# A change to a kernel

A Trainium2 kernel in Tile. Each change is traced through the code before it is run; then its result is given, and at the end why.

## The inputs

From the reference program:

~~~python
kernel_name = 'mk_xattn_ffn_d1_seqx_r8_18c863'
~~~

The reference program's inputs, by name, type and shape:

~~~text
x: float32 [8, 128, 512]
ctx_4096: float32 [8, 128, 512]
mask_1x1xSxS2_bk0: bool [1, 1, 128, 128]
L0_xattn_Wq: float32 [512, 4096]
L0_xattn_Wk: float32 [512, 1024]
L0_xattn_Wv: float32 [512, 1024]
L0_xattn_Wo: float32 [4096, 512]
L0_ffn_w1: float32 [1376, 512]
L0_ffn_w2: float32 [1376, 512]
L0_ffn_w3: float32 [512, 1376]
~~~

## The kernel

This version passes the check below.

~~~python
import math
from contextlib import ExitStack
import numpy as np
import concourse.bass as bass
import concourse.tile as tile
from concourse import mybir
from concourse.masks import make_identity
from concourse._compat import with_exitstack
F32 = mybir.dt.float32
F32R = mybir.dt.float32r
BF16 = mybir.dt.bfloat16
I32 = mybir.dt.int32
U8 = mybir.dt.uint8
AF = mybir.ActivationFunctionType
ALU = mybir.AluOpType
AX = mybir.AxisListType
P = 128
B, T, D = 8, 128, 512
NH, NKV, HD = 32, 8, 128
G = NH // NKV
H = 1376
KT = D // P
NHT = (H + P - 1) // P
EPS = 1e-5
ATTN_MULT = 0.08838834764831845
CAP = 30.0
BLK = 64
NF4 = np.array(
    [-1.0, -0.6961928009986877, -0.5250730514526367, -0.39491748809814453,
     -0.28444138169288635, -0.18477343022823334, -0.09105003625154495, 0.0,
     0.07958029955625534, 0.16093020141124725, 0.24611230194568634,
     0.33791524171829224, 0.44070982933044434, 0.5626170039176941,
     0.7229568362236023, 1.0], dtype=np.float32)
BOUNDS = (NF4[:-1] + NF4[1:]) * np.float32(0.5)
BIG = 2.0 ** 100
NEG = [i for i in range(15) if NF4[i] < 0]
POS = [i for i in range(15) if NF4[i + 1] > 0]
def tables():
    e = np.arange(0, HD, 2, dtype=np.float32)
    inv = (np.float32(1.0) / np.float32(10000.0) ** (e / np.float32(HD))).astype(np.float32)
    phase = np.arange(T, dtype=np.float32)[:, None] * inv[None, :]
    phase = np.tile(phase, (1, 2)).T
    cos, sin = np.cos(phase).astype(np.float32), np.sin(phase).astype(np.float32)
    sgn = sin.copy()
    sgn[:HD // 2] *= -1
    bias = np.array([np.nextafter(BOUNDS[i], np.float32(np.inf)) if i in NEG else -BOUNDS[i]
                     for i in range(15)] + [0], dtype=np.float32) * np.float32(BIG)
    return (np.ascontiguousarray(np.stack([cos, sgn])),
            np.ascontiguousarray(np.broadcast_to(bias, (P, 16))))
@with_exitstack
def block_kernel(ctx: ExitStack, tc: tile.TileContext, x, ctxt, mask, wq, wk, wv, wo, w1, w2, w3,
                 rope_tab, nf_bias, out):
    nc = tc.nc
    V, S, Q, E = nc.vector, nc.scalar, nc.gpsimd, nc.tensor
    cp = ctx.enter_context(tc.tile_pool(name="const", bufs=1))
    dram = ctx.enter_context(tc.tile_pool(name="dram", bufs=1, space=bass.MemoryType.DRAM))
    ps = ctx.enter_context(tc.tile_pool(name="ps", bufs=2, space=bass.MemoryType.PSUM))
    tp = ctx.enter_context(tc.tile_pool(name="tp", bufs=2))
    nf = ctx.enter_context(tc.tile_pool(name="nf", bufs=2))
    def bank(tag, name):
        return ps.tile([P, 512], F32, tag=tag, name=name, bufs=2 if tag in ("q", "tr") else 1)
    w12t_d = dram.tile([NHT, 2, P, 2, KT, P], F32, name="w12t_d")
    kr_d = dram.tile([NKV, 2, P, 512], F32, name="kr_d")
    v_d = dram.tile([NKV, P, B, HD], F32, name="v_d")
    dq3_d = dram.tile([P, 4 * H], F32, name="dq3_d")
    ident = cp.tile([P, P], F32, name="ident")
    make_identity(nc, ident)
    tab = cp.tile([P, 2, T], F32, name="tab")
    bias = cp.tile([P, 16], F32, name="bias")
    acc = [cp.tile([P, D], F32, name=f"acc{b}") for b in range(B)]
    def rsqrt(v, y, n, name):
        i = tp.tile([P, n], I32, tag="rs_i", name=f"i_{name}")
        t = tp.tile([P, n], F32, tag="rs_t", name=f"t_{name}")
        V.tensor_single_scalar(i, v.bitcast(I32), 1, op=ALU.logical_shift_right)
        V.tensor_scalar(y.bitcast(I32), i, -1.0, float(0x5F3759DF), ALU.mult, ALU.add)
        for _ in range(4):
            V.tensor_tensor(t, y, y, ALU.mult)
            V.scalar_tensor_tensor(t, t, -0.5, v, ALU.mult, ALU.mult)
            V.scalar_tensor_tensor(y, t, 1.5, y, ALU.add, ALU.mult)
    class LayerNorm:
        def __init__(self, bs, name):
            self.bs, self.name = list(bs), name
            n = len(self.bs)
            self.mv = tp.tile([P, n, 2], F32, tag="ln_mv", name=f"mv_{name}")
            self.y = tp.tile([P, n], F32, tag="ln_y", name=f"y_{name}")
            v = tp.tile([P, n], F32, tag="ln_v", name=f"v_{name}")
            for i, b in enumerate(self.bs):
                st = tp.tile([P, 6], F32, tag="ln_st", name=f"st_{name}_{b}")
                V.bn_stats(st, acc[b])
                V.bn_aggr(self.mv[:, i], st)
            V.tensor_single_scalar(v, self.mv[:, :, 1], EPS, op=ALU.add)
            rsqrt(v, self.y, n, name)
        def rows(self, b):
            i = self.bs.index(b)
            xn = tp.tile([P, D], F32, tag="t2", name=f"xn_{self.name}_{b}")
            V.tensor_scalar(xn, acc[b], self.mv[:, i, 0:1], self.y[:, i:i + 1], ALU.subtract, ALU.mult)
            return xn
    def split(hi, lo, src, engine):
        S.copy(hi, src)
        engine.tensor_tensor(lo, src, hi, ALU.subtract)
    def transposed(hi, lo, src, name, tag="tr"):
        pt = bank(tag, f"pt_{name}")
        for k in range(KT):
            E.transpose(pt[:, k * P:(k + 1) * P], src[:, k * P:(k + 1) * P], ident)
        split(hi, lo, pt.rearrange("p (k t) -> p k t", k=KT), V)
    def product(out, pairs):
        n = len(pairs)
        for i, ((ah, al), (bh, bl)) in enumerate(pairs):
            E.matmul(out, ah, bl, start=i == 0, stop=False)
            E.matmul(out, ah, bh, start=False, stop=False)
            E.matmul(out, al, bh, start=False, stop=i == n - 1)
    class Unit:
        def __init__(self, i):
            self.i, self.h, self.u = i, i if i < NHT else None, i - NHT
            self.n = 1024 if i < NHT else min(1024, 4 * H - self.u * 1024)
            self.nb = self.n // BLK
        def load(self):
            w = self.w = nf.tile([P, 1024], F32, tag="nf_w", name=f"w_{self.i}", bufs=3)[:, :self.n]
            if self.h is None:
                lo = self.u * 1024
                nc.sync.dma_start(w, w3.rearrange("(p e) h -> p (e h)", e=4)[:, lo:lo + self.n])
                return
            rows = slice(self.h * P, min(H, self.h * P + P))
            n = rows.stop - rows.start
            if n < P:
                Q.memset(w, 0.0)
            for j, src in enumerate((w1, w2)):
                nc.sync.dma_start(w[:n, j * D:(j + 1) * D], src[rows])
        def blocks(self, ap):
            return ap.rearrange("p (b k) -> p b k", k=BLK)
        def each(self, ap):
            return ap.unsqueeze(2).to_broadcast([P, self.nb, BLK])
        def scale(self):
            self.a = nf.tile([P, 16], F32, tag="nf_a", name=f"na_{self.i}")[:, :self.nb]
            r = self.r = nf.tile([P, 16], F32, tag="nf_r", name=f"nr_{self.i}")[:, :self.nb]
            V.tensor_reduce(self.a, self.blocks(self.w), AX.X, ALU.max, apply_absolute_value=True)
            V.tensor_single_scalar(r, self.a, 2.0 ** -126, op=ALU.max)
            V.reciprocal(r, r)
        def normalize(self):
            w = self.blocks(self.w)
            Q.tensor_tensor(w, w, self.each(self.r), ALU.mult)
        def bound(self, i):
            m = nf.tile([P, 1024], BF16, tag="nf_m", name=f"nm_{self.i}_{i}", bufs=3)[:, :self.n]
            up = i in POS
            S.activation(m, self.w, AF.Relu, bias=bias[:, i:i + 1], scale=BIG if up else -BIG)
            step = float(NF4[i + 1] - NF4[i])
            if i == NEG[-1]:
                self.c = nf.tile([P, 1024], F32, tag="nf_c", name=f"nc_{self.i}")[:, :self.n]
                V.tensor_single_scalar(self.c, m, step, op=ALU.min)
            else:
                V.scalar_tensor_tensor(self.c, m, step, self.c, ALU.min,
                                       ALU.subtract if i == POS[0] else ALU.add)
        def finish(self):
            Q.tensor_tensor(self.blocks(self.w), self.blocks(self.c), self.each(self.a), ALU.mult)
        def store(self, j, pool):
            if self.h is None:
                if j == 0:
                    lo = self.u * 1024
                    nc.sync.dma_start(dq3_d[:, lo:lo + self.n], self.w)
                return
            t = pool.tile([P, 2, KT, P], F32R, tag="nf_t", name=f"dqt_{self.h}_{j}")
            transposed(t[:, 0], t[:, 1], self.w[:, j * D:(j + 1) * D], f"h{self.h}_{j}")
            nc.sync.dma_start(w12t_d[self.h, j], t.bitcast(F32))
    units = [Unit(i) for i in range(NHT + 6)]
    def quantize(ids, pool):
        for i in ids:
            u = units[i]
            for k, b in enumerate(NEG[::-1] + POS):
                u.bound(b)
                if k in (5, 8) and i > 0 and i != ids[0]:
                    units[i - 1].store(k // 8, pool)
                if k == 9 and i + 2 < len(units):
                    units[i + 2].load()
                if i + 1 < len(units):
                    if k == 10:
                        units[i + 1].scale()
                    if k == 11:
                        units[i + 1].normalize()
                yield
            u.finish()
        yield
        for j in range(2):
            u.store(j, pool)
            yield
    def pump(stream, n):
        for _ in range(n):
            if next(stream, stream) is stream:
                return
    with ExitStack() as c1:
        a1 = c1.enter_context(tc.tile_pool(name="a1", bufs=1))
        wp = c1.enter_context(tc.tile_pool(name="wp", bufs=2))
        stream = quantize(range(NHT + 2), wp)
        xT = [a1.tile([P, KT, B * T], F32R, name=f"xT_{i}") for i in range(2)]
        cosq = a1.tile([P, T], F32, name="cosq")
        sgnq = a1.tile([P, T], F32, name="sgnq")
        mt = a1.tile([P, T], F32, name="mt")
        qr = {}
        def stage(src, shape, name):
            raw = wp.tile([P, 512], F32, tag="raw", name=f"raw_{name}", bufs=4)
            if len(shape) == 3:
                raw = raw.rearrange("p (k n) -> p k n", k=shape[1])
            nc.sync.dma_start(raw, src)
            return raw
        def columns(w, h, name):
            raw = stage(w[h], [P, KT, HD], name)
            t = wp.tile([P, 2, KT, HD], F32R, tag="wq", name=name, bufs=5)
            return t, lambda: split(t[:, 0], t[:, 1], raw, Q)
        def rope(dst, src, cos, sgn, name):
            hd = HD // 2
            every = lambda ap: ap.unsqueeze(1).to_broadcast([P, 4, T])
            src4 = src.rearrange("p (b t) -> p b t", t=T)
            c = tp.tile([P, 4, T], F32, tag="t1", name=f"rc_{name}")
            s = tp.tile([P, 4, T], F32, tag="t2", name=f"rs_{name}")
            S.copy(s[:hd], src4[hd:])
            S.copy(s[hd:], src4[:hd])
            V.tensor_tensor(c, src4, every(cos), ALU.mult)
            Q.tensor_tensor(s, s, every(sgn), ALU.mult)
            return lambda: V.tensor_tensor(dst, c, s, ALU.add)
        wqt, todo = {}, {}
        def load_q(kv, g):
            wqt[kv, g], todo["q", kv, g] = columns(wq, kv * G + g, f"wq_{kv}_{g}")
        def q_proj(u, g):
            kv, half = divmod(u, 2)
            if g == 0:
                qr[u] = a1.tile([P, 4, G, T], F32, tag="qr", name=f"qr_{u}", bufs=2)
            pq = bank("q", f"pq_{u}_{g}")
            w = wqt[kv, g]
            cols = slice(half * 512, half * 512 + 512)
            product(pq, [((w[:, 0, k], w[:, 1, k]), (xT[0][:, k, cols], xT[1][:, k, cols])) for k in range(KT)])
            return rope(qr[u][:, :, g, :], pq, cosq, sgnq, f"q{u}_{g}")
        with ExitStack() as c3:
            kv1 = c3.enter_context(tc.tile_pool(name="kv1", bufs=2))
            cT = [kv1.tile([P, KT, B * T], F32R, name=f"cT_{i}", bufs=1) for i in range(2)]
            wkt, wvt = {}, {}
            def load_c(half):
                cols = slice(half * 512, half * 512 + 512)
                for k in range(KT):
                    raw = stage(ctxt[k * P:(k + 1) * P, cols], [P, 512], f"c_{half}_{k}")
                    split(cT[0][:, k, cols], cT[1][:, k, cols], raw, V)
            def load_v(j):
                t = wvt[j] = kv1.tile([P, 2, KT, 512], F32R, tag="wv", name=f"wv_{j}", bufs=1)
                for k in range(KT):
                    raw = stage(wv[k * P:(k + 1) * P, j * 512:(j + 1) * 512], [P, 512], f"wv_{j}_{k}")
                    split(t[:, 0, k], t[:, 1, k], raw, Q)
            def k_proj(kv, half):
                cols = slice(half * 512, half * 512 + 512)
                pk = bank("q", f"pk_{kv}_{half}")
                w = wkt[kv]
                product(pk, [((w[:, 0, k], w[:, 1, k]), (cT[0][:, k, cols], cT[1][:, k, cols])) for k in range(KT)])
                kr = kv1.tile([P, 512], F32, tag="kr", name=f"kr_{kv}_{half}")
                rope(kr.rearrange("p (b t) -> p b t", t=T), pk, tab[:, 0], tab[:, 1], f"k{kv}_{half}")()
                nc.sync.dma_start(kr_d[kv, half], kr)
            def v_proj(j, b):
                own = slice(b * T, b * T + T)
                pv = bank("tr", f"pvp_{j}_{b}")
                w = wvt[j]
                product(pv, [((cT[0][:, k, own], cT[1][:, k, own]), (w[:, 0, k], w[:, 1, k])) for k in range(KT)])
                v = kv1.tile([P, 4, HD], F32, tag="v", name=f"v_{j}_{b}")
                S.copy(v, pv.rearrange("p (a d) -> p a d", a=4))
                nc.sync.dma_start(v_d[4 * j:4 * j + 4, :, b, :].rearrange("a p d -> p a d"), v)
            def load_k(kv):
                wkt[kv], later = columns(wk, kv, f"wk_{kv}")
                later()
            load_k(0)
            load_c(0)
            nc.sync.dma_start(tab, rope_tab.rearrange("c d t -> d c t"))
            load_c(1)
            units[0].load()
            nc.sync.dma_start(bias, nf_bias)
            load_v(0)
            units[1].load()
            load_k(1)
            mk8 = a1.tile([P, T], U8, name="mk8")
            nc.sync.dma_start(mk8, mask)
            for b in range(B):
                nc.sync.dma_start(acc[b], x[b])
            units[0].scale()
            units[0].normalize()
            vs = [[0, 1], [2, 3], [4, 5], [6, 7], [], [8, 9, 10], [11, 12, 13], [14, 15]]
            for kv in range(NKV):
                for half in range(2):
                    k_proj(kv, half)
                    pump(stream, 2)
                if 0 < kv and kv + 1 < NKV:
                    load_k(kv + 1)
                for n in vs[kv]:
                    v_proj(*divmod(n, B))
                    pump(stream, 1)
                if kv == 0:
                    mf = a1.tile([P, T], F32, name="mf")
                    V.tensor_copy(mf, mk8)
                    ones = a1.tile([P, P], F32, name="ones")
                    Q.memset(ones, 1.0)
                    pm = bank("s", "pm")
                    E.transpose(pm[:, :T], mf, ident)
                    V.tensor_copy(mt, pm[:, :T])
                    pa = bank("s", "pa")
                    E.matmul(pa[:, :T], ones, mt, start=True, stop=True)
                    some = a1.tile([P, T], F32, name="some")
                    V.tensor_single_scalar(some, pa[:, :T], 1.0, op=ALU.min)
                    V.tensor_tensor(cosq, tab[:, 0], some, ALU.mult)
                    V.tensor_tensor(sgnq, tab[:, 1], some, ALU.mult)
                    V.tensor_scalar(some, some, -1.0, 1.0, ALU.mult, ALU.add)
                    V.tensor_tensor(mt, mt, some, ALU.max)
                if kv == 1:
                    ln = LayerNorm(range(B), "x")
                if 2 <= kv < 6:
                    for b in (2 * kv - 4, 2 * kv - 3):
                        transposed(*(t[:, :, b * T:(b + 1) * T] for t in xT), ln.rows(b), f"x{b}", "s")
                if kv == 3:
                    load_v(1)
                if kv >= 5:
                    for g in ([0], [1], [2, 3])[kv - 5]:
                        load_q(0, g)
                        todo["q", 0, g]()
            for g in range(G):
                q_proj(0, g)()
                pump(stream, 1)
        at = c1.enter_context(tc.tile_pool(name="at", bufs=2))
        wot, krt, vt, em, aT, ad = {}, {}, {}, {}, {}, {}
        def load_o(kv, g):
            h = kv * G + g
            raw = stage(wo[h * HD:(h + 1) * HD], [P, D], f"wo_{kv}_{g}")
            t = wot[kv, g] = at.tile([P, 2, D], F32R, tag="wo", name=f"wo_{kv}_{g}", bufs=8)
            todo["o", kv, g] = lambda: split(t[:, 0], t[:, 1], raw, Q)
        def load_kv(kv):
            for half in range(2):
                krt[kv, half] = at.tile([P, 512], F32, tag="kr", name=f"krt_{kv}_{half}", bufs=4)
                nc.sync.dma_start(krt[kv, half], kr_d[kv, half])
            vt[kv] = at.tile([P, B, HD + 1], F32, tag="v", name=f"vt_{kv}")
            nc.sync.dma_start(vt[kv][:, :, :HD], v_d[kv])
            Q.memset(vt[kv][:, :, HD:], 1.0)
        def where(i):
            u, bb = divmod(i, 4)
            return u, u // 2, (u % 2) * 4 + bb, bb
        def scores(i):
            u, kv, b, bb = where(i)
            pl = bank("s", f"pl_{i}")
            E.matmul(pl, krt[kv, u % 2][:, bb * T:(bb + 1) * T], qr[u][:, bb].rearrange("p g t -> p (g t)"),
                     start=True, stop=True)
            th = at.tile([P, 512], F32, tag="th", name=f"th_{i}", bufs=3)
            S.activation(th, pl, AF.Tanh, scale=ATTN_MULT / CAP)
            S.activation(th, th, AF.Exp, scale=CAP)
            em[i] = th.rearrange("p (g t) -> p g t", g=G)
            Q.tensor_tensor(em[i], em[i], mt.unsqueeze(1).to_broadcast([P, G, T]), ALU.mult)
        def values(i):
            u, kv, b, bb = where(i)
            ad[i] = at.tile([P, G, HD], F32, tag="ad", name=f"ad_{i}")
            pv = ps.tile([P, G, 256], F32, tag="pv", name=f"pv_{i}", bufs=1)
            for g in range(G):
                E.matmul(pv[:, g, :HD + 1], em[i][:, g], vt[kv][:, b], start=True, stop=True)
            rs = tp.tile([P, G], F32, tag="rs", name=f"rs_{i}")
            V.reciprocal(rs.unsqueeze(2), pv[:, :, HD:HD + 1])
            V.tensor_tensor(ad[i], pv[:, :, :HD], rs.unsqueeze(2).to_broadcast([P, G, HD]), ALU.mult)
        def turn(i):
            aT[i] = at.tile([P, 2, G, T], F32R, tag="aT", name=f"aT_{i}")
            transposed(aT[i][:, 0], aT[i][:, 1], ad[i].rearrange("p g d -> p (g d)"), f"a{i}")
        def project(i):
            u, kv, b, bb = where(i)
            po = bank("wo", f"po_{i}")
            product(po, [((aT[i][:, 0, g], aT[i][:, 1, g]), (wot[kv, g][:, 0], wot[kv, g][:, 1]))
                         for g in range(G)])
            V.tensor_tensor(acc[b], acc[b], po, ALU.add)
        load_kv(0)
        for g in range(G):
            load_o(0, g)
            todo["o", 0, g]()
        N = 2 * NKV * 4
        for i in range(N + 3):
            u, kv, b, bb = where(i)
            s8 = i % 8
            more = i < N and kv + 1 < NKV
            if more:
                if s8 == 0:
                    load_kv(kv + 1)
                if s8 < 4:
                    load_q(kv + 1, s8)
                else:
                    load_o(kv + 1, s8 - 4)
            if 0 <= i - 3:
                project(i - 3)
            if 0 <= i - 2 < N:
                turn(i - 2)
            pump(stream, 1)
            added = q_proj(u + 1, bb) if i < N and u + 1 < 2 * NKV else None
            if 0 <= i - 1 < N:
                values(i - 1)
            if i < N:
                scores(i)
            if added:
                added()
            pump(stream, 1 + i % 2)
            if more:
                todo["q" if s8 < 4 else "o", kv + 1, s8 % 4]()
        pump(stream, 10 ** 6)
    f1 = ctx.enter_context(tc.tile_pool(name="f1", bufs=1))
    f2 = ctx.enter_context(tc.tile_pool(name="f2", bufs=2))
    stream = quantize(range(NHT + 2, len(units)), f2)
    hT = f1.tile([P, NHT, B * T], F32, name="hT")
    big = [2, KT, 512]
    def wide(name):
        return f1.tile([P] + big, F32R, tag="big", name=name, bufs=4)
    xT2 = [wide(f"xT2_{i}") for i in range(2)]
    for bs in (range(4), [4], [5], [6], [7]):
        ln = LayerNorm(bs, f"y{bs[0]}")
        for b in bs:
            o = (b % 4) * T
            transposed(*(xT2[b // 4][:, i, :, o:o + T] for i in range(2)), ln.rows(b), f"y{b}", "s")
    w12 = {}
    def gate_up(half, h):
        if h not in w12:
            w12[h] = f2.tile([P, 2, 2, KT, P], F32R, tag="w12", name=f"w12_{h}", bufs=3)
            nc.gpsimd.dma_start(w12[h], w12t_d[h].rearrange("j p i k n -> p j i k n"))
        w = w12[h]
        pg, pu = bank("q", f"pg_{half}_{h}"), bank("tr", f"pu_{half}_{h}")
        for j, p in enumerate((pg, pu)):
            product(p, [((w[:, j, 0, k], w[:, j, 1, k]), (xT2[half][:, 0, k], xT2[half][:, 1, k]))
                        for k in range(KT)])
        sg = tp.tile([P, 512], F32, tag="t1", name=f"sg_{half}_{h}")
        S.activation(sg, pg, AF.Silu)
        V.tensor_tensor(hT[:, h, half * 512:half * 512 + 512], sg, pu, ALU.mult)
    order = [(0, 0), (0, 1), (1, 0), (1, 1)] + [(half, h) for h in range(2, NHT) for half in range(2)]
    for half, h in order:
        gate_up(half, h)
        pump(stream, 3)
    pump(stream, 10 ** 6)
    w3t = [wide(f"w3t_{i}") for i in range((NHT + 3) // 4)]
    def turn_w3(h):
        n = min(P, H - h * P)
        pt = bank(("s", "wo")[h % 2], f"pt3_{h}")
        d3 = f2.tile([P, 4, P], F32, tag="d3", name=f"d3_{h}")[:, :, :n]
        nc.sync.dma_start(d3, dq3_d.rearrange("p (e h) -> p e h", e=4)[:, :, h * P:h * P + n])
        for e in range(4):
            E.transpose(pt[:n, e * P:(e + 1) * P], d3[:, e], ident)
        split(*(w3t[h // 4][:n, i, h % 4].rearrange("p (c e) -> p c e", e=4) for i in range(2)),
              pt[:n].rearrange("p (e c) -> p c e", e=4), V)
    for h in range(NHT):
        turn_w3(h)
    for b in range(B):
        pd = bank("q", f"pd_{b}")
        hs = f2.tile([P, 2, NHT, P], F32R, tag="w12", name=f"hs_{b}", bufs=3)
        split(hs[:, 0], hs[:, 1], hT[:, :, b * T:(b + 1) * T], V)
        pairs = []
        for h in range(NHT):
            n = min(P, H - h * P)
            t = w3t[h // 4]
            pairs.append(((hs[:n, 0, h], hs[:n, 1, h]), (t[:n, 0, h % 4], t[:n, 1, h % 4])))
        product(pd, pairs)
        o = f2.tile([P, D], F32, tag="o", name=f"o_{b}")
        V.tensor_tensor(o, acc[b], pd, ALU.add)
        nc.sync.dma_start(out[b], o)
_INS = ["x", "ctx_4096", "mask_1x1xSxS2_bk0", "L0_xattn_Wq", "L0_xattn_Wk", "L0_xattn_Wv",
        "L0_xattn_Wo", "L0_ffn_w1", "L0_ffn_w2", "L0_ffn_w3"]
def laid_out(name, a):
    if a.dtype == np.bool_:
        return a.reshape(a.shape[-2:])
    if name == "ctx_4096":
        return np.ascontiguousarray(a.reshape(B * T, D).T)
    if name in ("L0_xattn_Wq", "L0_xattn_Wk"):
        return np.ascontiguousarray(a.reshape(KT, P, -1, HD).transpose(2, 1, 0, 3))
    return a
def kernel(**inputs):
    import concourse.bacc as bacc
    from concourse.bass_utils import run_bass_kernel_spmd
    nc = bacc.Bacc("TRN2", target_bir_lowering=False, num_devices=1)
    arrays, args = {}, []
    for name in _INS:
        arrays[f"in_{name}"] = laid_out(name, np.ascontiguousarray(inputs[name]))
    arrays["in_rope"], arrays["in_bias"] = tables()
    for name, a in arrays.items():
        args.append(nc.dram_tensor(name, a.shape, mybir.dt.from_np(a.dtype), kind="ExternalInput").ap())
    args.append(nc.dram_tensor("out", (B, T, D), F32, kind="ExternalOutput").ap())
    with tile.TileContext(nc) as tc:
        block_kernel(tc, *args)
    r = run_bass_kernel_spmd(nc, [arrays], core_ids=[0])
    return r.results[0]["out"]
~~~

## The check

Each version is built for the chip and then run in the instruction-level simulator with its race detector on. The run must end, and the outputs must be finite and agree with the reference within bounds. A version can fail by a data race, a semaphore race, a deadlock, NaN or inf, wrong values, a read of memory that it has not written, or a refusal by the build. The simulator fills memory that was never written with NaN and refuses most reads of bytes that still belong to an earlier tile. Tile gives a tile its slot at its first write; tiles of one tag take their slots in the order in which the code first writes them, while other ready work may be reordered; a deadlock over slots is found when the kernel is built.

## Change 1, to the kernel above

~~~diff
--- before.py
+++ after.py
@@ -57,6 +57,8 @@
     ps = ctx.enter_context(tc.tile_pool(name="ps", bufs=2, space=bass.MemoryType.PSUM))
     tp = ctx.enter_context(tc.tile_pool(name="tp", bufs=2))
     nf = ctx.enter_context(tc.tile_pool(name="nf", bufs=2))
+    xp = ctx.enter_context(tc.tile_pool(name="xp", bufs=2))
+    ctx.enter_context(tc.manual_schedule())
     def bank(tag, name):
         return ps.tile([P, 512], F32, tag=tag, name=name, bufs=2 if tag in ("q", "tr") else 1)
     w12t_d = dram.tile([NHT, 2, P, 2, KT, P], F32, name="w12t_d")
@@ -152,23 +154,23 @@
                                        ALU.subtract if i == POS[0] else ALU.add)
         def finish(self):
             Q.tensor_tensor(self.blocks(self.w), self.blocks(self.c), self.each(self.a), ALU.mult)
-        def store(self, j, pool):
+        def store(self, j):
             if self.h is None:
                 if j == 0:
                     lo = self.u * 1024
                     nc.sync.dma_start(dq3_d[:, lo:lo + self.n], self.w)
                 return
-            t = pool.tile([P, 2, KT, P], F32R, tag="nf_t", name=f"dqt_{self.h}_{j}")
+            t = nf_t[0].tile([P, 2, KT, P], F32R, tag="nf_t", name=f"dqt_{self.h}_{j}")
             transposed(t[:, 0], t[:, 1], self.w[:, j * D:(j + 1) * D], f"h{self.h}_{j}")
             nc.sync.dma_start(w12t_d[self.h, j], t.bitcast(F32))
+    nf_t = []
     units = [Unit(i) for i in range(NHT + 6)]
-    def quantize(ids, pool):
-        for i in ids:
-            u = units[i]
+    def quantize():
+        for i, u in enumerate(units):
             for k, b in enumerate(NEG[::-1] + POS):
                 u.bound(b)
-                if k in (5, 8) and i > 0 and i != ids[0]:
-                    units[i - 1].store(k // 8, pool)
+                if k in (5, 8) and i > 0:
+                    units[i - 1].store(k // 8)
                 if k == 9 and i + 2 < len(units):
                     units[i + 2].load()
                 if i + 1 < len(units):
@@ -180,17 +182,19 @@
             u.finish()
         yield
         for j in range(2):
-            u.store(j, pool)
-            yield
-    def pump(stream, n):
+            u.store(j)
+        yield
+    stream = quantize()
+    def pump(n):
         for _ in range(n):
-            if next(stream, stream) is stream:
-                return
+            next(stream, None)
+    def wide(name, pool=xp):
+        return pool.tile([P, 2, KT, 512], F32R, tag="wide", name=name)
     with ExitStack() as c1:
+        wp = c1.enter_context(tc.tile_pool(name="wp", bufs=2))
         a1 = c1.enter_context(tc.tile_pool(name="a1", bufs=1))
-        wp = c1.enter_context(tc.tile_pool(name="wp", bufs=2))
-        stream = quantize(range(NHT + 2), wp)
-        xT = [a1.tile([P, KT, B * T], F32R, name=f"xT_{i}") for i in range(2)]
+        nf_t.append(wp)
+        xT = [wide(f"xT_{i}") for i in range(2)]
         cosq = a1.tile([P, T], F32, name="cosq")
         sgnq = a1.tile([P, T], F32, name="sgnq")
         mt = a1.tile([P, T], F32, name="mt")
@@ -224,98 +228,130 @@
             if g == 0:
                 qr[u] = a1.tile([P, 4, G, T], F32, tag="qr", name=f"qr_{u}", bufs=2)
             pq = bank("q", f"pq_{u}_{g}")
-            w = wqt[kv, g]
-            cols = slice(half * 512, half * 512 + 512)
-            product(pq, [((w[:, 0, k], w[:, 1, k]), (xT[0][:, k, cols], xT[1][:, k, cols])) for k in range(KT)])
-            return rope(qr[u][:, :, g, :], pq, cosq, sgnq, f"q{u}_{g}")
+            w, t = wqt[kv, g], xT[half]
+            product(pq, [((w[:, 0, k], w[:, 1, k]), (t[:, 0, k], t[:, 1, k])) for k in range(KT)])
+            return lambda: rope(qr[u][:, :, g, :], pq, cosq, sgnq, f"q{u}_{g}")
         with ExitStack() as c3:
             kv1 = c3.enter_context(tc.tile_pool(name="kv1", bufs=2))
             cT = [kv1.tile([P, KT, B * T], F32R, name=f"cT_{i}", bufs=1) for i in range(2)]
             wkt, wvt = {}, {}
             def load_c(half):
                 cols = slice(half * 512, half * 512 + 512)
-                for k in range(KT):
-                    raw = stage(ctxt[k * P:(k + 1) * P, cols], [P, 512], f"c_{half}_{k}")
-                    split(cT[0][:, k, cols], cT[1][:, k, cols], raw, V)
+                raws = [stage(ctxt[k * P:(k + 1) * P, cols], [P, 512], f"c_{half}_{k}") for k in range(KT)]
+                return [lambda k=k, raw=raw: split(cT[0][:, k, cols], cT[1][:, k, cols], raw, V)
+                        for k, raw in enumerate(raws)]
             def load_v(j):
                 t = wvt[j] = kv1.tile([P, 2, KT, 512], F32R, tag="wv", name=f"wv_{j}", bufs=1)
-                for k in range(KT):
-                    raw = stage(wv[k * P:(k + 1) * P, j * 512:(j + 1) * 512], [P, 512], f"wv_{j}_{k}")
-                    split(t[:, 0, k], t[:, 1, k], raw, Q)
+                raws = [stage(wv[k * P:(k + 1) * P, j * 512:(j + 1) * 512], [P, 512], f"wv_{j}_{k}")
+                        for k in range(KT)]
+                return [lambda k=k, raw=raw: split(t[:, 0, k], t[:, 1, k], raw, Q) for k, raw in enumerate(raws)]
+            def load_k(kv):
+                wkt[kv], later = columns(wk, kv, f"wk_{kv}")
+                return [later]
             def k_proj(kv, half):
                 cols = slice(half * 512, half * 512 + 512)
                 pk = bank("q", f"pk_{kv}_{half}")
                 w = wkt[kv]
                 product(pk, [((w[:, 0, k], w[:, 1, k]), (cT[0][:, k, cols], cT[1][:, k, cols])) for k in range(KT)])
-                kr = kv1.tile([P, 512], F32, tag="kr", name=f"kr_{kv}_{half}")
-                rope(kr.rearrange("p (b t) -> p b t", t=T), pk, tab[:, 0], tab[:, 1], f"k{kv}_{half}")()
-                nc.sync.dma_start(kr_d[kv, half], kr)
+                def later():
+                    kr = kv1.tile([P, 512], F32, tag="kr", name=f"kr_{kv}_{half}")
+                    add = rope(kr.rearrange("p (b t) -> p b t", t=T), pk, tab[:, 0], tab[:, 1], f"k{kv}_{half}")
+                    def last():
+                        add()
+                        nc.sync.dma_start(kr_d[kv, half], kr)
+                    return last
+                return later
             def v_proj(j, b):
                 own = slice(b * T, b * T + T)
                 pv = bank("tr", f"pvp_{j}_{b}")
                 w = wvt[j]
                 product(pv, [((cT[0][:, k, own], cT[1][:, k, own]), (w[:, 0, k], w[:, 1, k])) for k in range(KT)])
-                v = kv1.tile([P, 4, HD], F32, tag="v", name=f"v_{j}_{b}")
-                S.copy(v, pv.rearrange("p (a d) -> p a d", a=4))
-                nc.sync.dma_start(v_d[4 * j:4 * j + 4, :, b, :].rearrange("a p d -> p a d"), v)
-            def load_k(kv):
-                wkt[kv], later = columns(wk, kv, f"wk_{kv}")
-                later()
-            load_k(0)
-            load_c(0)
+                def later():
+                    v = kv1.tile([P, 4, HD], F32, tag="v", name=f"v_{j}_{b}")
+                    S.copy(v, pv.rearrange("p (a d) -> p a d", a=4))
+                    return lambda: nc.sync.dma_start(
+                        v_d[4 * j:4 * j + 4, :, b, :].rearrange("a p d -> p a d"), v)
+                return later
+            mk8 = a1.tile([P, T], U8, name="mk8")
+            def masks():
+                mf = a1.tile([P, T], F32, name="mf")
+                V.tensor_copy(mf, mk8)
+                ones = a1.tile([P, P], F32, name="ones")
+                Q.memset(ones, 1.0)
+                pm = bank("s", "pm")
+                E.transpose(pm[:, :T], mf, ident)
+                V.tensor_copy(mt, pm[:, :T])
+                pa = bank("wo", "pa")
+                E.matmul(pa[:, :T], ones, mt, start=True, stop=True)
+                some = a1.tile([P, T], F32, name="some")
+                V.tensor_single_scalar(some, pa[:, :T], 1.0, op=ALU.min)
+                V.tensor_tensor(cosq, tab[:, 0], some, ALU.mult)
+                V.tensor_tensor(sgnq, tab[:, 1], some, ALU.mult)
+                V.tensor_scalar(some, some, -1.0, 1.0, ALU.mult, ALU.add)
+                V.tensor_tensor(mt, mt, some, ALU.max)
+            def normal(b):
+                own = slice(b % 4 * T, b % 4 * T + T)
+                transposed(xT[b // 4][:, 0, :, own], xT[b // 4][:, 1, :, own], ln[0].rows(b), f"x{b}",
+                           ("s", "wo")[b % 2])
+            def loads():
+                for b in range(B):
+                    nc.sync.dma_start(acc[b], x[b])
+                units[0].load()
+                units[1].load()
+                nc.sync.dma_start(bias, nf_bias)
+                nc.sync.dma_start(mk8, mask)
+            def first():
+                units[0].scale()
+                units[0].normalize()
+            def load_first_q(g):
+                load_q(0, g)
+                return [todo["q", 0, g]]
+            ln = []
+            ks = [(kv, half) for kv in range(NKV) for half in range(2)]
+            tiles = [("k", 0, 0), ("k", 1, 0), ("k", 0, 1), ("k", 1, 1), ("v", 0, 0), ("v", 0, 1)]
+            rest = ks[4:]
+            tiles += [("k",) + rest[0], ("k",) + rest[1], ("v", 0, 2), ("v", 0, 3), ("k",) + rest[2], ("k",) + rest[3],
+                      ("v", 0, 4), ("v", 0, 5), ("k",) + rest[4], ("k",) + rest[5], ("v", 0, 6), ("v", 0, 7)]
+            tiles += [("k",) + r for r in rest[6:10]]
+            tiles += [("v", 1, 0), ("v", 1, 1), ("k",) + rest[10], ("v", 1, 2), ("v", 1, 3), ("k",) + rest[11]]
+            tiles += [("v", 1, b) for b in range(4, 8)] + [("q", 0, g) for g in range(G)]
+            make = {"k": k_proj, "v": v_proj, "q": q_proj}
+            seen = [t[0] for t in tiles]
+            assert len(tiles) == 36
+            loading = {0: lambda: load_c(1), 1: lambda: load_k(2), 2: lambda: load_v(0), 4: loads, 8: lambda: load_k(3),
+                       12: lambda: load_k(4), 15: lambda: load_k(5), 17: lambda: load_k(6), 18: lambda: load_v(1),
+                       20: lambda: load_k(7), 24: lambda: load_first_q(0), 26: lambda: load_first_q(1),
+                       28: lambda: load_first_q(2), 30: lambda: load_first_q(3)}
+            now = load_k(0) + load_c(0)
             nc.sync.dma_start(tab, rope_tab.rearrange("c d t -> d c t"))
-            load_c(1)
-            units[0].load()
-            nc.sync.dma_start(bias, nf_bias)
-            load_v(0)
-            units[1].load()
-            load_k(1)
-            mk8 = a1.tile([P, T], U8, name="mk8")
-            nc.sync.dma_start(mk8, mask)
-            for b in range(B):
-                nc.sync.dma_start(acc[b], x[b])
-            units[0].scale()
-            units[0].normalize()
-            vs = [[0, 1], [2, 3], [4, 5], [6, 7], [], [8, 9, 10], [11, 12, 13], [14, 15]]
-            for kv in range(NKV):
-                for half in range(2):
-                    k_proj(kv, half)
-                    pump(stream, 2)
-                if 0 < kv and kv + 1 < NKV:
-                    load_k(kv + 1)
-                for n in vs[kv]:
-                    v_proj(*divmod(n, B))
-                    pump(stream, 1)
-                if kv == 0:
-                    mf = a1.tile([P, T], F32, name="mf")
-                    V.tensor_copy(mf, mk8)
-                    ones = a1.tile([P, P], F32, name="ones")
-                    Q.memset(ones, 1.0)
-                    pm = bank("s", "pm")
-                    E.transpose(pm[:, :T], mf, ident)
-                    V.tensor_copy(mt, pm[:, :T])
-                    pa = bank("s", "pa")
-                    E.matmul(pa[:, :T], ones, mt, start=True, stop=True)
-                    some = a1.tile([P, T], F32, name="some")
-                    V.tensor_single_scalar(some, pa[:, :T], 1.0, op=ALU.min)
-                    V.tensor_tensor(cosq, tab[:, 0], some, ALU.mult)
-                    V.tensor_tensor(sgnq, tab[:, 1], some, ALU.mult)
-                    V.tensor_scalar(some, some, -1.0, 1.0, ALU.mult, ALU.add)
-                    V.tensor_tensor(mt, mt, some, ALU.max)
-                if kv == 1:
-                    ln = LayerNorm(range(B), "x")
-                if 2 <= kv < 6:
-                    for b in (2 * kv - 4, 2 * kv - 3):
-                        transposed(*(t[:, :, b * T:(b + 1) * T] for t in xT), ln.rows(b), f"x{b}", "s")
-                if kv == 3:
-                    load_v(1)
-                if kv >= 5:
-                    for g in ([0], [1], [2, 3])[kv - 5]:
-                        load_q(0, g)
-                        todo["q", 0, g]()
-            for g in range(G):
-                q_proj(0, g)()
-                pump(stream, 1)
+            now += load_k(1)
+            for f in now:
+                f()
+            due, later, last, evac = [], [], [], None
+            for n, (what, i, j) in enumerate(tiles):
+                if n in loading:
+                    due += loading[n]() or []
+                new = make[what](i, j)
+                if evac:
+                    last.append(evac())
+                evac = new
+                for f in due[:4 if n < 4 else 2]:
+                    f()
+                due = due[4 if n < 4 else 2:]
+                if n == 7:
+                    first()
+                if n == 9:
+                    masks()
+                if n == 11:
+                    ln.append(LayerNorm(range(B), "x"))
+                if 14 <= n < 30 and n % 2 == 0:
+                    normal((n - 14) // 2)
+                if n >= 12:
+                    pump(1)
+                for f in last:
+                    f()
+                last = []
+            evac()()
         at = c1.enter_context(tc.tile_pool(name="at", bufs=2))
         wot, krt, vt, em, aT, ad = {}, {}, {}, {}, {}, {}
         def load_o(kv, g):
@@ -366,6 +402,13 @@
             load_o(0, g)
             todo["o", 0, g]()
         N = 2 * NKV * 4
+        xT2 = {}
+        def normal2(b):
+            if b % 4 == 0:
+                xT2[b // 4] = wide(f"xT2_{b // 4}")
+            t = xT2[b // 4]
+            own = slice(b % 4 * T, b % 4 * T + T)
+            return lambda xn: transposed(t[:, 0, :, own], t[:, 1, :, own], xn, f"y{b}", "tr")
         for i in range(N + 3):
             u, kv, b, bb = where(i)
             s8 = i % 8
@@ -381,51 +424,43 @@
                 project(i - 3)
             if 0 <= i - 2 < N:
                 turn(i - 2)
-            pump(stream, 1)
-            added = q_proj(u + 1, bb) if i < N and u + 1 < 2 * NKV else None
+            pump(1)
+            turned = q_proj(u + 1, bb)() if i < N and u + 1 < 2 * NKV else None
             if 0 <= i - 1 < N:
                 values(i - 1)
             if i < N:
                 scores(i)
-            if added:
-                added()
-            pump(stream, 1 + i % 2)
+            if turned:
+                turned()
+            pump(2)
             if more:
                 todo["q" if s8 < 4 else "o", kv + 1, s8 % 4]()
-        pump(stream, 10 ** 6)
-    f1 = ctx.enter_context(tc.tile_pool(name="f1", bufs=1))
+            if 0 <= i - 60 < 4:
+                xn = LayerNorm([i - 60], f"y{i - 60}").rows(i - 60)
+                normal2(i - 60)(xn)
     f2 = ctx.enter_context(tc.tile_pool(name="f2", bufs=2))
-    stream = quantize(range(NHT + 2, len(units)), f2)
-    hT = f1.tile([P, NHT, B * T], F32, name="hT")
-    big = [2, KT, 512]
-    def wide(name):
-        return f1.tile([P] + big, F32R, tag="big", name=name, bufs=4)
-    xT2 = [wide(f"xT2_{i}") for i in range(2)]
-    for bs in (range(4), [4], [5], [6], [7]):
-        ln = LayerNorm(bs, f"y{bs[0]}")
-        for b in bs:
-            o = (b % 4) * T
-            transposed(*(xT2[b // 4][:, i, :, o:o + T] for i in range(2)), ln.rows(b), f"y{b}", "s")
+    f1 = ctx.enter_context(tc.tile_pool(name="f1", bufs=2))
+    hT = [f1.tile([P, min(4, NHT - i), B * T], F32, name=f"hT_{i}", bufs=1) for i in range(0, NHT, 4)]
     w12 = {}
+    def load_w12(h):
+        w12[h] = f2.tile([P, 2, 2, KT, P], F32R, tag="w12", name=f"w12_{h}", bufs=3)
+        nc.gpsimd.dma_start(w12[h], w12t_d[h].rearrange("j p i k n -> p j i k n"))
     def gate_up(half, h):
         if h not in w12:
-            w12[h] = f2.tile([P, 2, 2, KT, P], F32R, tag="w12", name=f"w12_{h}", bufs=3)
-            nc.gpsimd.dma_start(w12[h], w12t_d[h].rearrange("j p i k n -> p j i k n"))
-        w = w12[h]
+            load_w12(h)
+        w, t = w12[h], xT2[half]
         pg, pu = bank("q", f"pg_{half}_{h}"), bank("tr", f"pu_{half}_{h}")
-        for j, p in enumerate((pg, pu)):
-            product(p, [((w[:, j, 0, k], w[:, j, 1, k]), (xT2[half][:, 0, k], xT2[half][:, 1, k]))
-                        for k in range(KT)])
-        sg = tp.tile([P, 512], F32, tag="t1", name=f"sg_{half}_{h}")
-        S.activation(sg, pg, AF.Silu)
-        V.tensor_tensor(hT[:, h, half * 512:half * 512 + 512], sg, pu, ALU.mult)
-    order = [(0, 0), (0, 1), (1, 0), (1, 1)] + [(half, h) for h in range(2, NHT) for half in range(2)]
-    for half, h in order:
-        gate_up(half, h)
-        pump(stream, 3)
-    pump(stream, 10 ** 6)
-    w3t = [wide(f"w3t_{i}") for i in range((NHT + 3) // 4)]
+        for i, p in enumerate((pg, pu)):
+            product(p, [((w[:, i, 0, k], w[:, i, 1, k]), (t[:, 0, k], t[:, 1, k])) for k in range(KT)])
+        def later():
+            sg = tp.tile([P, 512], F32, tag="t1", name=f"sg_{half}_{h}")
+            S.activation(sg, pg, AF.Silu)
+            V.tensor_tensor(hT[h // 4][:, h % 4, half * 512:half * 512 + 512], sg, pu, ALU.mult)
+        return later
+    w3t = {}
     def turn_w3(h):
+        if h % 4 == 0:
+            w3t[h // 4] = wide(f"w3t_{h // 4}", f1 if h < 8 else xp)
         n = min(P, H - h * P)
         pt = bank(("s", "wo")[h % 2], f"pt3_{h}")
         d3 = f2.tile([P, 4, P], F32, tag="d3", name=f"d3_{h}")[:, :, :n]
@@ -434,17 +469,43 @@
             E.transpose(pt[:n, e * P:(e + 1) * P], d3[:, e], ident)
         split(*(w3t[h // 4][:n, i, h % 4].rearrange("p (c e) -> p c e", e=4) for i in range(2)),
               pt[:n].rearrange("p (e c) -> p c e", e=4), V)
-    for h in range(NHT):
-        turn_w3(h)
+    hs = {}
+    def split_h(b):
+        t = hs[b] = f2.tile([P, 2, NHT, P], F32R, tag="w12", name=f"hs_{b}", bufs=3)
+        for i, ht in enumerate(hT):
+            n = ht.shape[1]
+            split(t[:, 0, 4 * i:4 * i + n], t[:, 1, 4 * i:4 * i + n], ht[:, :, b * T:(b + 1) * T], V)
+    order = [(0, 0), (0, 1), (1, 0), (1, 1)]
+    for h in range(2, NHT - 2):
+        order += [(0, h), (1, h)]
+    order += [(0, NHT - 2), (0, NHT - 1), (1, NHT - 2), (1, NHT - 1)]
+    load_w12(0)
+    load_w12(1)
+    later = None
+    for n, (half, h) in enumerate(order):
+        new = gate_up(half, h)
+        if n < 2:
+            for b in (4 + 2 * n, 5 + 2 * n):
+                normal2(b)(LayerNorm([b], f"y{b}").rows(b))
+        if later:
+            later()
+        later = new
+        pump(3 if n < 16 else 10 ** 6 if n == 16 else 0)
+        if n % 2 == 1 and h + 1 < NHT and h + 1 not in w12:
+            load_w12(h + 1)
+        for k in {17: (0, 1), 18: (2, 3), 19: (4, 5), 20: (6, 7), 21: (8, 9, 10)}.get(n, ()):
+            turn_w3(k)
+    later()
+    split_h(0)
     for b in range(B):
+        if b + 1 < B:
+            split_h(b + 1)
         pd = bank("q", f"pd_{b}")
-        hs = f2.tile([P, 2, NHT, P], F32R, tag="w12", name=f"hs_{b}", bufs=3)
-        split(hs[:, 0], hs[:, 1], hT[:, :, b * T:(b + 1) * T], V)
         pairs = []
         for h in range(NHT):
             n = min(P, H - h * P)
             t = w3t[h // 4]
-            pairs.append(((hs[:n, 0, h], hs[:n, 1, h]), (t[:n, 0, h % 4], t[:n, 1, h % 4])))
+            pairs.append(((hs[b][:n, 0, h], hs[b][:n, 1, h]), (t[:n, 0, h % 4], t[:n, 1, h % 4])))
         product(pd, pairs)
         o = f2.tile([P, D], F32, tag="o", name=f"o_{b}")
         V.tensor_tensor(o, acc[b], pd, ALU.add)
~~~

### Trace

1. The diff by hunk.
- Pools: adds `xp` (bufs=2) and enters `tc.manual_schedule()`.
- `store`: takes its pool from `nf_t[0]`. `quantize` becomes one generator over all 17 units, and `pump(n)` calls `next(stream, None)`.
- `wide`: [P,2,4,512] F32R, tag `wide`, in `xp` or `f1`. `xT` becomes two such tiles.
- `q_proj`, `k_proj` and `v_proj` now return deferred evacuations. The loads return deferred splits, driven by `tiles` and `loading`.
- Attention loop: it pumps 3 per trip, and `normal2` runs at i=60..63 on bank tag `tr`.
- FFN: `hT` becomes three tiles, `gate_up` returns `later`, `w12` is prefetched, `turn_w3` moves into the loop, and `split_h` is added.

2. Space. Bytes per partition:
- Base: const about 17984, tp about 8704, nf 26880, xp 32768, giving 86336.
- c1: wp 8192+20480+8192=36864, a1 19584. kv1 is 57344, so the projection phase totals 200128.
- at: 32768+8192+8256+6144+4096+8192=67648, so the attention phase totals 210432. The limit is about 208 KiB. The old layout held the same 32768 bytes of `xT` inside `a1`, so the sum is unchanged.
- FFN: f2 is 3·11264+4096+4096=41984. f1 is 16384+16384+12288+32768=77824. The total is 206144.
All three phases fit. PSUM stays at q 2, tr 2, s 1, wo 1, pv 2 = 8 banks.

3. Does the stream store every w1/w2 unit before `wp` closes and before `w12t_d` is read? NEG has 7 entries and POS 8, so a unit takes 15 yields. Unit 10's second store comes at i=11, k=8, pump 11·15+9=174. Pumps inside c1 are 24 (n=12..35) plus 67·3=201, or 225. Later units have `self.h is None` and touch no `nf_t`. The remaining yields finish by `10 ** 6 if n == 16`, and `turn_w3` starts at n=17, so `dq3_d` is written first.

4. Projection order. `rest` starts at (2,0).
- k2 is at n=6,7 (loaded n=1), k3 at 10,11 (loaded 8), k4 at 14,15 (12), k5 at 18,19 (15), k6 at 20,21 (17), k7 at 24 and 27 (20).
- `load_v(1)` at n=18 splits two pieces at 18 and two at 19. The last `wv_0` use is n=17, and v(1,0) is n=22.
- `load_c(1)` is fully split at n=0, before k(0,1) at n=2.
- The q weights come at 24, 26, 28, 30 and are used from 32.
Each read has its writer ahead of it.

5. Tag `raw` has 4 slots, yet `load_k(0) + load_c(0)` and `load_k(1)` write six raws before the first `f()`. Can this lock? Raw 5 on the sync queue waits for the split of raw 1, and that split is on Scalar and GpSimd, which need only raw 1. The cross-queue waits form no cycle if order is kept per engine. The later bursts hold at most four.

6. PSUM in the projections. `pk_n` reuses the slot of the q-tag tile two before it, which was evacuated at least one iteration earlier by `last.append(evac())`. The stream's first `tr` transpose is pump 21, at n=32, after the last v evacuation in that same iteration. `normal` uses `("s", "wo")` and evacuates at once.

7. `xp` slots. `xT_0`'s last use is u=14, issued at i=52..55; `xT2_0` is written at i=60. `xT_1` ends at i=59 and `xT2_1` comes in the FFN. `w3t_2` is written at n=21 (h=8), and the last half-0 gate is n=19. `acc[0]` gets its final add from `project(56)` at i=59, before LayerNorm at i=60. No stale read arises.

8. `w12` slots (3). 0 and 1 are loaded first, 2 at n=1, 3 at n=5 after n=2's last use of 0, and 9 at n=17. 10 is loaded inside `gate_up` at n=19. `hs_0`, `hs_1` and `hs_2` follow the released 8, 9 and 10. This closes.

9. PSUM at the start of the FFN, tag `tr`, 2 slots. `gate_up` allocates `pu` in `tr`, and its only reader is `V.tensor_tensor(..., sg, pu, ALU.mult)` inside `later`. The loop order is `new = gate_up(half, h)`, then `if n < 2:` two `normal2` calls, then `if later: later()`.
- n=0: `pu_0_0` takes one slot. `pt_y4` and `pt_y5` share the other in turn if any free slot may be taken. No `later` runs, since it is None.
- n=1: `pu_0_1` takes the second slot, while `pu_0_0` is still unread. `normal2(6)` then calls `transposed(..., "tr")`, which needs a third.

10. Can `pt_y6` get a slot? It must wait for `pu_0_0`'s multiply on Vector. In code order that multiply follows `split` of `pt_y6`: `S.copy(hi, src)` on Scalar, and the subtract on Vector. The Silu for `sg_0_0` also follows that `S.copy` on Scalar. The Trainium skill's PSUM page says ScalarE and VectorE queues are strict FIFO. So TensorE waits for Vector's multiply, Scalar's copy waits for TensorE's transposes, and the Silu sits behind the copy. Vector's subtract waits for the copy, with the multiply behind the subtract. That is a closed cycle.

11. Does anything break it? The passing kernel emitted Silu and multiply inside `gate_up`, so `pu` was always read before the next `tr` request. A reordering scheduler could issue the ready Silu and multiply first. The change enters `tc.manual_schedule()` around everything, and that name points to code order per engine. Its definition is not shown, so this remains the uncertain link.

12. Remaining places: `turn_w3` uses `s` and `wo`, evacuated at once. `pd` in `q` follows the final `later()`. Rope's `t2` slots are shared with `xn`, with each add before the next rope.

13. Weighing. Data order, space and stale reads all close. The one fault is the third live `tr` bank at n=1. With code order kept it locks on every run, and the build's slot handling would be the first to meet it. Only a scheduler that still reorders would let the version pass. The forecast is a deadlock.

Verdict before the run: it deadlocks (chance of passing: 25 in 100).

### Result

The version deadlocked.

~~~text
DeadlockException: Deadlock detected!
Tile pt_y6_6355 (needed by I-6356, InstMatmult from kernel.py::106) is waiting for a slot of tag 'tr' of pool 'ps' (bufs=2); all of that tag's slots are held by pu_0_0_6203, pu_0_1_6305.
If the tiles on a line above must be live at the same time, raise bufs= for their tag or give some of them another tag.
  line 534, in kernel: with tile.TileContext(nc) as tc:
~~~

## Trying a fix

Steps 9 and 10 found this fault: the message's `pt_y6_6355` is the third `tr` bank, and `pu_0_0_6203` and `pu_0_1_6305` hold both slots (`bufs=2`). The multiply that frees `pu_0_0` must be emitted before `normal2(6)`, so `later()` has to move ahead of it.

~~~diff
--- before.py
+++ after.py
@@ -485,9 +485,9 @@
     for n, (half, h) in enumerate(order):
         new = gate_up(half, h)
+        if later:
+            later()
         if n < 2:
             for b in (4 + 2 * n, 5 + 2 * n):
                 normal2(b)(LayerNorm([b], f"y{b}").rows(b))
-        if later:
-            later()
         later = new
         pump(3 if n < 16 else 10 ** 6 if n == 16 else 0)
~~~

At n=1 `later()` now reads `pu_0_0` before `pt_y6` asks for a slot; `pt_y6` and `pt_y7` then share that slot in turn beside `pu_0_1`, and `pu_1_0` follows them. `xT2_1` is still complete before the first half-1 gate at n=2. No space or tile is added. The risk is a second fault later in the FFN, but the `w12`, `wide`, `q` and `d3` slots all recount as released in order, so a pass is likely. Chance of passing: 85 in 100.

The patched version passed the check.

The pass confirms that the cycle is gone and that no second fault stood behind it for this check; the patched version was not run on a chip. It cures the fault and keeps the change, giving up only the layer norms and transposes of `acc[6]` and `acc[7]` ahead of the first Silu and multiply. "has to move" is too strong: banks `s` and `wo`, holding no unread tile there, could take the y rows instead.

## Why change 1 failed

A slot is freed only after its tile's last reader. The message's list of holders shows that the builder did not pull that reader forward under `tc.manual_schedule()`; no printed definition says so. In code order the passing kernel was protected twice: it ran Silu and the multiply inside `gate_up`, and it turned the y rows through tag `s` before the loop.

On a chip. The build stops while the instructions are being ordered, so no program exists and nothing reaches a chip.

The trace in hindsight. The forecast was right; steps 9 and 10 decided it, and both hold.

Step 11 rested on the name `manual_schedule`, whose definition is not printed; the message settles that doubt for this case. The patched version leaves the six-raw burst of step 5 and the projection order as they stand, so neither is a fault for this check.

To carry over. When a change defers the last reader of a pool's tile under a manual schedule, count the live tiles of its tag at every request of that tag written before the deferred read. Include the requests of helpers that occur only in the first trips.
